# GpSimd instruction stream in the fast path's edge-sum pass: a small scratch write placed among the indirect row gathers

A Trainium2 kernel in raw Bass, reviewed for correctness before it was run.

## The reference

~~~python
import numpy as np
import jax
import jax.numpy as jnp
def _softmax(x, axis=-1):
    return jax.nn.softmax(x, axis=axis)
def _gelu(x):
    return jax.nn.gelu(x, approximate=True)
def _silu(x):
    return jax.nn.silu(x)
def _sigmoid(x):
    return jax.nn.sigmoid(x)
def _layernorm(x, axis=-1, eps=1e-05):
    m = jnp.mean(x, axis=axis, keepdims=True)
    v = jnp.var(x, axis=axis, keepdims=True)
    return (x - m) / jnp.sqrt(v + eps)
def _scatter_add(tgt, idx, src, axis=0):
    return tgt.at[idx].add(src)
def _segment_sum(src, seg, n):
    return jax.ops.segment_sum(src, seg, n)
kernel_name = 'mk_gnn_preln_d4_gnn_r8_c6f7a5'
def setup_inputs(seed: int=0):
    np.random.seed(seed)
    _w = jnp.asarray
    def _rec_inputs():
        import jax
        import jax.numpy as jnp
        _gk = jax.random.key(seed)
        x = -0.0001006 + 1 * jax.random.normal(jax.random.fold_in(_gk, 1), (6250, 96), jnp.float32)
        src = jax.random.randint(jax.random.fold_in(_gk, 2), (200000,), 0, 6250, jnp.int32)
        dst = jax.random.randint(jax.random.fold_in(_gk, 3), (200000,), 0, 6250, jnp.int32)
        _o = jnp.argsort(dst, stable=True)
        src = src[_o]
        dst = dst[_o]
        edge_attr_32 = 0.000196303 + 1.00016 * jax.random.normal(jax.random.fold_in(_gk, 12), (200000, 32), jnp.float32)
        return (x, src, dst, edge_attr_32)
    x, src, dst, edge_attr_32 = _rec_inputs()
    def _L0_gnn_setup():
        import jax, jax.numpy as jnp
        import numpy as np
        N_NODES = 6250
        N_EDGES = 100000
        D = 96
        N_LAYERS = 3
        key = jax.random.key(seed)
        ks = jax.random.split(key, 8)
        s = 1.0 / np.sqrt(D)
        x = jax.random.normal(ks[0], (N_NODES, D), dtype=jnp.float32)
        edge_index = jax.random.randint(ks[1], (2, N_EDGES), 0, N_NODES, dtype=jnp.int32)
        W_in = jax.random.normal(ks[2], (D, D), dtype=jnp.float32) * s
        b_in = jnp.zeros((D,), dtype=jnp.float32)
        gcn_W = jax.random.normal(ks[3], (N_LAYERS, D, D), dtype=jnp.float32) * s
        gcn_b = jnp.zeros((N_LAYERS, D), dtype=jnp.float32)
        W_out = jax.random.normal(ks[4], (D, D), dtype=jnp.float32) * s
        b_out = jnp.zeros((D,), dtype=jnp.float32)
        return {'x': x, 'edge_index': edge_index, 'W_in': W_in, 'b_in': b_in, 'gcn_W': gcn_W, 'gcn_b': gcn_b, 'W_out': W_out, 'b_out': b_out}
    _L0_gnn_all = _L0_gnn_setup()
    _L0_gnn_in = {k: v for k, v in _L0_gnn_all.items() if k in ('W_in', 'b_in', 'gcn_W', 'gcn_b', 'W_out', 'b_out')}
    del _L0_gnn_all
    def _L1_gnn_setup():
        import jax, jax.numpy as jnp
        import numpy as np
        N = 6250
        E = 100000
        D = 96
        def _gcn_conv(x, W, b, src, dst, norm, n):
            h = x @ W
            msg = h[src] * norm[:, None]
            out = jax.ops.segment_sum(msg, dst, num_segments=n)
            return out + b
        key = jax.random.key(seed)
        ks = jax.random.split(key, 6)
        scale = 1.0 / np.sqrt(D)
        return {'x': jax.random.normal(ks[0], (N, D), jnp.float32), 'edge_index': jax.random.randint(ks[1], (2, E), 0, N, dtype=jnp.int64), 'W1': jax.random.normal(ks[2], (D, D), jnp.float32) * scale, 'b1': jnp.zeros((D,), jnp.float32), 'a1': jnp.full((1,), 0.25, jnp.float32), 'W2': jax.random.normal(ks[3], (D, D), jnp.float32) * scale, 'b2': jnp.zeros((D,), jnp.float32)}
    _L1_gnn_all = _L1_gnn_setup()
    _L1_gnn_in = {k: v for k, v in _L1_gnn_all.items() if k in ('W1', 'b1', 'a1', 'W2', 'b2')}
    del _L1_gnn_all
    def _L2_gnn_setup():
        import jax, jax.numpy as jnp
        import numpy as np
        N, E = (6250, 100000)
        ND, ED = (96, 32)
        def _gelu(x):
            return jax.nn.gelu(x, approximate=False)
        key = jax.random.key(seed)
        ks = jax.random.split(key, 16)
        s = lambda fan_in: 1.0 / np.sqrt(fan_in)
        inp = {'x': jax.random.normal(ks[0], (N, ND), jnp.float32), 'edge_index': jax.random.randint(ks[1], (2, E), 0, N, jnp.int32), 'edge_attr': jax.random.normal(ks[2], (E, ED), jnp.float32), 'mW1': jax.random.uniform(ks[3], (ND + ED, ND), jnp.float32, -s(ND + ED), s(ND + ED)), 'mb1': jnp.zeros((ND,), jnp.float32), 'mW2': jax.random.uniform(ks[4], (ND, ND), jnp.float32, -s(ND), s(ND)), 'mb2': jnp.zeros((ND,), jnp.float32), 'gW1': jax.random.uniform(ks[5], (ND + ED, ND), jnp.float32, -s(ND + ED), s(ND + ED)), 'gb1': jnp.zeros((ND,), jnp.float32), 'gW2': jax.random.uniform(ks[6], (ND, 1), jnp.float32, -s(ND), s(ND)), 'gb2': jnp.zeros((1,), jnp.float32), 'uW1': jax.random.uniform(ks[7], (2 * ND, ND), jnp.float32, -s(2 * ND), s(2 * ND)), 'ub1': jnp.zeros((ND,), jnp.float32), 'uW2': jax.random.uniform(ks[8], (ND, ND), jnp.float32, -s(ND), s(ND)), 'ub2': jnp.zeros((ND,), jnp.float32), 'ln_g': jnp.ones((ND,), jnp.float32), 'ln_b': jnp.zeros((ND,), jnp.float32)}
        return inp
    _L2_gnn_all = _L2_gnn_setup()
    _L2_gnn_in = {k: v for k, v in _L2_gnn_all.items() if k in ('mW1', 'mb1', 'mW2', 'mb2', 'gW1', 'gb1', 'gW2', 'gb2', 'uW1', 'ub1', 'uW2', 'ub2', 'ln_g', 'ln_b')}
    del _L2_gnn_all
    def _L3_gnn_setup():
        import jax, jax.numpy as jnp
        import numpy as np
        N_NODES = 6250
        N_EDGES = 100000
        D_MODEL = 96
        HEADS = 4
        key = jax.random.key(seed)
        ks = jax.random.split(key, 6)
        scale = 1.0 / np.sqrt(D_MODEL)
        return {'embeds': jax.random.normal(ks[0], (N_NODES, D_MODEL), dtype=jnp.float32), 'qW': jax.random.normal(ks[1], (D_MODEL, D_MODEL), dtype=jnp.float32) * scale, 'kW': jax.random.normal(ks[2], (D_MODEL, D_MODEL), dtype=jnp.float32) * scale, 'vW': jax.random.normal(ks[3], (D_MODEL, D_MODEL), dtype=jnp.float32) * scale, 'rows': jax.random.randint(ks[4], (N_EDGES,), 0, N_NODES, dtype=jnp.int32), 'cols': jax.random.randint(ks[5], (N_EDGES,), 0, N_NODES, dtype=jnp.int32)}
    _L3_gnn_all = _L3_gnn_setup()
    _L3_gnn_in = {k: v for k, v in _L3_gnn_all.items() if k in ('qW', 'kW', 'vW')}
    del _L3_gnn_all
    return {'x': x, 'src': src, 'dst': dst, 'edge_attr_32': edge_attr_32, 'L0_gnn_W_in': _L0_gnn_in['W_in'], 'L0_gnn_b_in': _L0_gnn_in['b_in'], 'L0_gnn_gcn_W': _L0_gnn_in['gcn_W'], 'L0_gnn_gcn_b': _L0_gnn_in['gcn_b'], 'L0_gnn_W_out': _L0_gnn_in['W_out'], 'L0_gnn_b_out': _L0_gnn_in['b_out'], 'L1_gnn_W1': _L1_gnn_in['W1'], 'L1_gnn_b1': _L1_gnn_in['b1'], 'L1_gnn_a1': _L1_gnn_in['a1'], 'L1_gnn_W2': _L1_gnn_in['W2'], 'L1_gnn_b2': _L1_gnn_in['b2'], 'L2_gnn_mW1': _L2_gnn_in['mW1'], 'L2_gnn_mb1': _L2_gnn_in['mb1'], 'L2_gnn_mW2': _L2_gnn_in['mW2'], 'L2_gnn_mb2': _L2_gnn_in['mb2'], 'L2_gnn_gW1': _L2_gnn_in['gW1'], 'L2_gnn_gb1': _L2_gnn_in['gb1'], 'L2_gnn_gW2': _L2_gnn_in['gW2'], 'L2_gnn_gb2': _L2_gnn_in['gb2'], 'L2_gnn_uW1': _L2_gnn_in['uW1'], 'L2_gnn_ub1': _L2_gnn_in['ub1'], 'L2_gnn_uW2': _L2_gnn_in['uW2'], 'L2_gnn_ub2': _L2_gnn_in['ub2'], 'L2_gnn_ln_g': _L2_gnn_in['ln_g'], 'L2_gnn_ln_b': _L2_gnn_in['ln_b'], 'L3_gnn_qW': _L3_gnn_in['qW'], 'L3_gnn_kW': _L3_gnn_in['kW'], 'L3_gnn_vW': _L3_gnn_in['vW']}
def reference(x, src, dst, edge_attr_32, L0_gnn_W_in, L0_gnn_b_in, L0_gnn_gcn_W, L0_gnn_gcn_b, L0_gnn_W_out, L0_gnn_b_out, L1_gnn_W1, L1_gnn_b1, L1_gnn_a1, L1_gnn_W2, L1_gnn_b2, L2_gnn_mW1, L2_gnn_mb1, L2_gnn_mW2, L2_gnn_mb2, L2_gnn_gW1, L2_gnn_gb1, L2_gnn_gW2, L2_gnn_gb2, L2_gnn_uW1, L2_gnn_ub1, L2_gnn_uW2, L2_gnn_ub2, L2_gnn_ln_g, L2_gnn_ln_b, L3_gnn_qW, L3_gnn_kW, L3_gnn_vW):
    import jax
    import jax.numpy as jnp
    def _L0_gnn_ref(x, edge_index, W_in, b_in, gcn_W, gcn_b, W_out, b_out):
        import jax, jax.numpy as jnp
        import numpy as np
        N_NODES = 6250
        N_EDGES = 100000
        D = 96
        N_LAYERS = 3
        N = x.shape[0]
        loop = jnp.arange(N, dtype=edge_index.dtype)
        row = jnp.concatenate([edge_index[0], loop])
        col = jnp.concatenate([edge_index[1], loop])
        deg = jax.ops.segment_sum(jnp.ones_like(col, dtype=x.dtype), col, num_segments=N)
        dinv = jnp.where(deg > 0, jax.lax.rsqrt(deg), 0.0)
        norm = (dinv[row] * dinv[col])[:, None]
        def gcn_conv(h, W, b):
            hw = h @ W.T
            msg = norm * hw[row]
            out = jax.ops.segment_sum(msg, col, num_segments=N)
            return out + b
        h = jax.nn.relu(x @ W_in.T + b_in)
        for l in range(N_LAYERS):
            h = h + jax.nn.relu(gcn_conv(h, gcn_W[l], gcn_b[l]))
        return h @ W_out.T + b_out
    def _L1_gnn_ref(x, edge_index, W1, b1, a1, W2, b2):
        import jax, jax.numpy as jnp
        import numpy as np
        N = 6250
        E = 100000
        D = 96
        def _gcn_conv(x, W, b, src, dst, norm, n):
            h = x @ W
            msg = h[src] * norm[:, None]
            out = jax.ops.segment_sum(msg, dst, num_segments=n)
            return out + b
        n = x.shape[0]
        loop = jnp.arange(n, dtype=edge_index.dtype)
        src = jnp.concatenate([edge_index[0], loop])
        dst = jnp.concatenate([edge_index[1], loop])
        ones = jnp.ones(src.shape[0], dtype=x.dtype)
        deg = jax.ops.segment_sum(ones, dst, num_segments=n)
        dinv = jnp.where(deg > 0, jax.lax.rsqrt(deg), 0.0)
        norm = dinv[src] * dinv[dst]
        h = _gcn_conv(x, W1, b1, src, dst, norm, n)
        h = jnp.where(h > 0, h, a1 * h)
        h = _gcn_conv(h, W2, b2, src, dst, norm, n)
        return h
    def _L2_gnn_ref(x, edge_index, edge_attr, mW1, mb1, mW2, mb2, gW1, gb1, gW2, gb2, uW1, ub1, uW2, ub2, ln_g, ln_b):
        import jax, jax.numpy as jnp
        import numpy as np
        N, E = (6250, 100000)
        ND, ED = (96, 32)
        def _gelu(x):
            return jax.nn.gelu(x, approximate=False)
        src, dst = (edge_index[0], edge_index[1])
        edge_input = jnp.concatenate([x[src], edge_attr], axis=-1)
        messages = _gelu(edge_input @ mW1 + mb1) @ mW2 + mb2
        gates = jax.nn.sigmoid(_gelu(edge_input @ gW1 + gb1) @ gW2 + gb2)
        aggregated = jax.ops.segment_sum(messages * gates, dst, num_segments=x.shape[0])
        combined = jnp.concatenate([x, aggregated], axis=-1)
        update = _gelu(combined @ uW1 + ub1) @ uW2 + ub2
        h = x + update
        mu = jnp.mean(h, axis=-1, keepdims=True)
        var = jnp.mean(jnp.square(h - mu), axis=-1, keepdims=True)
        return (h - mu) * jax.lax.rsqrt(var + 1e-05) * ln_g + ln_b
    def _L3_gnn_ref(embeds, qW, kW, vW, rows, cols):
        import jax, jax.numpy as jnp
        import numpy as np
        N_NODES = 6250
        N_EDGES = 100000
        D_MODEL = 96
        HEADS = 4
        nvar, d = embeds.shape
        dh = d // HEADS
        e = rows.shape[0]
        q = (embeds[rows] @ qW).reshape(e, HEADS, dh)
        k = (embeds[cols] @ kW).reshape(e, HEADS, dh)
        v = (embeds[cols] @ vW).reshape(e, HEADS, dh)
        scores = jnp.clip(jnp.einsum('ehd,ehd->eh', q, k), -10.0, 10.0)
        exp_s = jnp.exp(scores)
        norms = jax.ops.segment_sum(exp_s, rows, num_segments=nvar)[rows]
        w = exp_s / (norms + 1e-08)
        res = jax.ops.segment_sum(w[:, :, None] * v, rows, num_segments=nvar).reshape(nvar, d)
        return embeds + res
    edge_index = jnp.stack([src, dst])
    h = jnp.maximum(_layernorm(x, axis=-1), 0.0)
    x = x + _L0_gnn_ref(h, edge_index, L0_gnn_W_in, L0_gnn_b_in, L0_gnn_gcn_W, L0_gnn_gcn_b, L0_gnn_W_out, L0_gnn_b_out)
    h = jnp.maximum(_layernorm(x, axis=-1), 0.0)
    x = x + _L1_gnn_ref(h, edge_index, L1_gnn_W1, L1_gnn_b1, L1_gnn_a1, L1_gnn_W2, L1_gnn_b2)
    h = jnp.maximum(_layernorm(x, axis=-1), 0.0)
    x = x + _L2_gnn_ref(h, edge_index, edge_attr_32, L2_gnn_mW1, L2_gnn_mb1, L2_gnn_mW2, L2_gnn_mb2, L2_gnn_gW1, L2_gnn_gb1, L2_gnn_gW2, L2_gnn_gb2, L2_gnn_uW1, L2_gnn_ub1, L2_gnn_uW2, L2_gnn_ub2, L2_gnn_ln_g, L2_gnn_ln_b)
    h = jnp.maximum(_layernorm(x, axis=-1), 0.0)
    x = x + _L3_gnn_ref(h, L3_gnn_qW, L3_gnn_kW, L3_gnn_vW, src, dst)
    return x
_drawn_inputs = setup_inputs
def setup_inputs(seed=0):
    import zlib
    import numpy as np
    out = dict(_drawn_inputs(seed))
    spreads = {'L0_gnn_b_in': (0.0, 0.1),
     'L0_gnn_gcn_b': (0.0, 0.1),
     'L0_gnn_b_out': (0.0, 0.1),
     'L1_gnn_b1': (0.0, 0.1),
     'L1_gnn_b2': (0.0, 0.1),
     'L2_gnn_mb1': (0.0, 0.1),
     'L2_gnn_mb2': (0.0, 0.1),
     'L2_gnn_gb1': (0.0, 2.0),
     'L2_gnn_ub1': (0.0, 0.429),
     'L2_gnn_ub2': (0.0, 0.1),
     'L2_gnn_ln_g': (1.0, 0.2),
     'L2_gnn_ln_b': (0.0, 0.1)}
    factors = {'L2_gnn_gW1': 8.0, 'L2_gnn_gW2': 8.0}
    for name, (base, spread) in spreads.items():
        noise = np.random.default_rng([zlib.crc32(name.encode()), seed]).standard_normal(out[name].shape)
        drawn = base * np.exp(spread * noise) if base else spread * noise
        out[name] = jnp.asarray(drawn.astype(out[name].dtype))
    for name, factor in factors.items():
        out[name] = (out[name] * factor).astype(out[name].dtype)
    return out
~~~

## The kernel before

This version passed the check below.

Parts that the change does not touch are left out, as marked.

~~~python
from contextlib import ExitStack
import numpy as np
import concourse.bass as bass
from concourse import mybir
F32 = mybir.dt.float32
BF16 = mybir.dt.bfloat16
F16 = mybir.dt.float16
I32 = mybir.dt.int32
ALU = mybir.AluOpType
ACT = mybir.ActivationFunctionType
AX_X = mybir.AxisListType.X
N = 6250
EDGES = 200000
D = 96
ED = 32
HEADS = 4
DH = D // HEADS
P = 128
TILES = -(-N // P)
NPAD = TILES * P
FULL = N // P
REST = N - FULL * P
GRP = 4
GROUPS = -(-TILES // GRP)
CH = P
U = 14
ITER = -(-EDGES // (CH * 2 * U))
STEPS = ITER * 2 * U
E = CH * STEPS
BATCHES = 2 * ITER
PADS = E - EDGES
assert PADS % (NPAD - N) == 0
EG = 4
UG = -(-U // EG)
PIECES = 4
BANKS = 7
assert U == 2 * BANKS
ROOM = 16
LEAD = 4
GATE_AT = 1
assert LEAD < BANKS
MW = D + 1
AW = D + HEADS
ACCS = 3
TRASH = P
AROWS = 50 * P
assert AROWS >= NPAD + TRASH
LAGS = 64
LISTS_FROM = 4
DHI = 20
GD = 8
WIN = 3 * P
SETS = 7
GRPS = TILES * P // GD
QG = GRPS // SETS
PER = P // GD
ROW = 392
KEYS = GD * TILES
SUB = 2
SUBS = GD // SUB
HOMES = 4
MARK = 4
assert PER // MARK == HOMES
START = 2
RUNS = PER * SUBS
KSTEP = SUB + 1
assert SUB * LAGS <= P
DEPTH = 4
assert QG * SETS == GRPS and QG <= P and E % ROW == 0
PARTS = 2
TOP_BITS = 14
ONE_BIT = float(1 << 23)
BOUNDED = ("W_in_T", "gcn_T0", "gcn_T1", "gcn_T2", "W_out_T", "L1_gnn_W1", "L1_gnn_W2")
HEADS_TOP, HEADS_UNIT = 4.0, 64.0
assert D * HEADS_TOP * HEADS_UNIT < 32768.0
HALF = (TILES + 1) // 2
DEEP = 6
assert TILES % DEEP == 1 and DEEP % 2 == 0
GW = 3 * D
BIASES = ["L0_gnn_b_in", "L0_gnn_b_out", "L1_gnn_b1", "L1_gnn_b2", "L2_gnn_mb1", "L2_gnn_gb1", "L2_gnn_mb2",
          "L2_gnn_ub1", "L2_gnn_ub2", "L2_gnn_ln_g", "L2_gnn_ln_b"]
WEIGHTS = ["W_in_T", "gcn_T0", "gcn_T1", "gcn_T2", "W_out_T", "L1_gnn_W1", "L1_gnn_W2", "mW1_x", "gW1_x",
           "L2_gnn_mW2", "uW1_x", "uW1_a", "L2_gnn_uW2", "L3_gnn_qW", "L3_gnn_kW", "L3_gnn_vW"]
C_ID, C_TRI, C_IOTA = 0, P, 2 * P
C_BEFORE = C_IOTA + GRP * P
C_TRASH = C_BEFORE + P
C_GRP = C_TRASH + 1
C_BOUND = C_GRP + GROUPS
C_OPEN = C_BOUND + SETS
C_SPARE = C_OPEN + 1
C_W = C_SPARE + 1
ZERO_ROW = E + 1
CONVS = 5
GATE, ATTEND = CONVS, CONVS + 1
AHEAD = 3
FAST_STAGES = 4 + 4 * GROUPS + 1
HW = 32
SB = GRP * P
LAG = 3
SLOTS = 4
MT = 7
CHUNKS = TILES // MT
RING = 3
assert CHUNKS * MT == TILES
STEPS_A = [(b, (d,)) for b in range(GROUPS - 1) for d in range(TILES)]
STEPS_A += [(GROUPS - 1, tuple(range(MT * c + lo, MT * c + hi))) for c in range(CHUNKS) for lo, hi in ((0, GRP), (GRP, MT))]
FIRST_A = [b * TILES for b in range(GROUPS)] + [len(STEPS_A)]
assert MT - GRP <= GRP and (NPAD - (GROUPS - 1) * SB) * GRP <= SB
HIGH, LOW = float(np.exp(np.float32(10.0))), float(np.exp(np.float32(-10.0)))
# ... lines 110 to 121 left out
def build(nc, x, src, dst, row_heads, src_rows, dst_rows, edge_t, consts, weights, bias, gcn_b, scalars, gate_w, mg_edge, qk_w, out):
    def dram(name, shape, dt=F32):
        return nc.dram_tensor(name, shape, dt, kind="Internal").ap()
# ... lines 125 to 138 left out
    with ExitStack() as ctx:
        def sb(name, shape, dt=F32):
            return ctx.enter_context(nc.sbuf_tensor(name, shape, dt))
        def ps(name, shape, dt=F32):
            return ctx.enter_context(nc.psum_tensor(name, shape, dt))
        def sem(name):
            return ctx.enter_context(nc.semaphore(name))
        X = sb("X", [P, TILES, D])
        H = sb("H", [P, TILES, D])
        T = sb("T", [P, TILES, D])
        VA = sb("VA", [P, TILES * (D + AW)])
        V = VA[:, 0:TILES * D].rearrange("p (t f) -> p t f", t=TILES)
        AGG = VA[:, TILES * D:].rearrange("p (t f) -> p t f", t=TILES)
        KV = VA[:, 0:TILES * 2 * D].rearrange("p (t f) -> p t f", t=TILES)
        GA = sb("GA", [P, 2 * ROOM * (GW + 2 * D)])
        G = GA[:, 0:2 * U * GW].rearrange("p (h u f) -> p h u f", h=2, u=U)
        A = GA[:, 2 * U * GW:2 * U * (GW + 2 * D)].rearrange("p (h u f) -> p h u f", h=2, u=U)
        R = sb("R", [CH, 2, U, AW])
        Mr = sb("M", [CH, ROOM, AW])
        M = Mr[:, 0:U, :]
        EA = sb("EA", [P, 2, UG, CH])
# ... lines 160 to 169 left out
        flag = sb("flag", [P, 1], I32)
        small = sb("small", [CH, 4, U * HEADS])
        C = sb("C", [P, C_W])
        W_all = sb("W", [P, len(WEIGHTS), D])
        W = W_all[0:D, :, :]
        W_sums = W_all[0:MW, WEIGHTS.index("L2_gnn_mW2"), :]
        B = sb("B", [P, len(BIASES) + 3, D])
        gw2 = sb("gw2", [P, D])
        sc = sb("sc", [P, 2])
        BD = sb("BD", [P, EG, 2, D])
# ... lines 180 to 215 left out
        spread = ea_flat[:, 0:6 * TILES].rearrange("p (t k) -> p t k", k=6)
        s_flat = small[:, :, :].rearrange("p k u -> p (k u)")
        def sets(ap, at, n):
            return ap[0:QG, at:at + SETS * n].rearrange("p (s f) -> p s f", s=SETS)
# ... lines 220 to 296 left out
        heads_t = VA[:, after + P // 2 + GRP * D:after + P // 2 + GRP * D + SB]
        rec = small[:, 0, 0:GRP * HEADS].rearrange("p (t e) -> p t e", t=GRP)
        Wqk = W[:, 0:3, :].rearrange("p n f -> p (n f)")[:, 0:2 * P].rearrange("p (k f) -> p k f", k=2)
        p_tr = [ps(f"p_tr{k}", [P, 512]) for k in (0, 1)]
# ... lines 301 to 309 left out
        gates = p_mm[1][0:CH, D:D + U]
        half_bias = small[:, 2, 0:1]
        p_top = p_e[3]
        n_top = len(BOUNDED) + 1
# ... lines 314 to 515 left out
                for g in range(GROUPS):
                    sp.wait_ge(table_ready, (k - 1) * GROUPS + g + 1)
                    group = slice(GRP * g, min(GRP * g + GRP, TILES))
                    for to, of in tables:
                        sp.dma_start(by_tile(to)[:, group, :], of[:, group, :]).then_inc(table_stored, 16)
            def load_src(h, i, s):
                sp.dma_start(si[h][:, :], src_c[:, at_batch(i, h)]).then_inc(s[h], 16)
            def load_edges(h, i):
                if not first(i):
                    sp.wait_ge(edge_added, i * (2 * UG) + UG * (h - 1))
                passed(sp, sp_passed)
                sp.dma_start(EA[:, h, :, :], edge_t[:, bass.ds(i * (2 * UG) + UG * h, UG), :]
                             ).then_inc(edge_landed[h], 16)
            def sum_pass():
                def load_batch(k):
                    if k >= 2:
                        sp.wait_ge(edge_product, k - 1)
                    sp.dma_start(EA[:, k % 2, :, :], edge_t[:, UG * k:UG * (k + 1), :]).then_inc(edge_landed[k % 2], 16)
                load_batch(0)
                load_batch(1)
                sp.wait_ge(rows_cleared, 1)
                sp.dma_start(run_m[E:E + 2 * P, :].rearrange("(p k) f -> p k f", k=2), R[:, 1, 0:2, :]
                             ).then_inc(spares_stored, 16)
                for k in range(BATCHES):
                    if k + 2 < BATCHES:
                        load_batch(k + 2)
                    sp.wait_ge(sums_ready[k % 2], k // 2 + 1)
                    sp.dma_start(by_chunk(run_m[0:E, :])[:, U * k:U * (k + 1), :], R[:, k % 2, :, :]
                                 ).then_inc(sums_stored[k % 2], 16)
            def place_nodes():
                by_set = "(s q k) -> q s k"
                sp.wait_ge(nodes_counted, 1)
                sp.dma_start(node_deg.rearrange(by_set, s=SETS, k=GD), deg_n).then_inc(nodes_stored, 16)
                sp.dma_start(node_ends.rearrange(by_set, s=SETS, k=GD), ends_n).then_inc(nodes_stored, 16)
                sp.wait_ge(nodes_stored, 32)
                sp.dma_start(deg[:, :], node_deg.rearrange("(t p) -> p t", p=P), allow_slow_non_contiguous=True
                             ).then_inc(nodes_landed, 16)
                sp.wait_ge(nodes_landed, 16)
                sp.dma_start(ends[:, :], node_ends.rearrange("(t p) -> p t", p=P), allow_slow_non_contiguous=True
                             ).then_inc(nodes_landed, 16)
            def store_adjacency():
                def store(d, b):
                    sp.wait_ge(counts_moved, d * PER + PER)
                    passed(sp, sp_passed)
                    sp.dma_start(adj_v[bass.ds(d, 1), :, 0:TILES * P].rearrange("o p f -> (o p) f"), blk[b]
                                 ).then_inc(adj_stored[b], 16)
                tiles(sp, store, 0)
                for b in (0, 1):
                    sp.wait_ge(adj_stored[b], 16 * ((TILES + 1 - b) // 2))
            def load_blocks(n):
                m = n - 1
                def load(d, b, r):
                    for c, (lo, hi) in enumerate(((0, HALF), (HALF, TILES))):
                        if not isinstance(d, int) or m * TILES + d >= DEEP:
                            sp.wait_ge(block_used, d * 2 + (m * TILES * 2 + c + 1 - 2 * DEEP))
                        passed(sp, sp_passed)
                        sp.dma_start(blk[b][:, lo * P:hi * P], adj_v[bass.ds(d, 1), :, lo * P:hi * P].rearrange(
                            "o p f -> (o p) f")).then_inc(block_landed[b][c], 16)
                if m == 0:
                    sp.wait_ge(conv_ready, TILES)
                deep_tiles(load, sp, m)
            def scatter_pass(n, stored):
                key_rows = src_rows if n == ATTEND else dst_rows
                def lists(h, i):
                    load_src(h, i, lists_landed)
                    sp.dma_start(di[h][:, :], dst_c[:, at_batch(i, h)]).then_inc(lists_landed[h], 16)
                    sp.dma_start(krow[:, h, :, :], key_rows[at_batch(i, h), :].unsqueeze(0).to_broadcast((CH, U, CH))
                                 ).then_inc(krow_landed[h], 16)
                    if n == GATE:
                        load_edges(h, i)
                sp.wait_ge(table_stored, 16 * GROUPS * stored)
                if n:
                    sp.wait_ge(zeros_wanted, n)
                    clear_sums()
                lists(0, 0)
                lists(1, 0)
                def body(i):
                    for h in (0, 1):
                        sp.wait_ge(gathered[n][h], (i + 1) * (16 * U * (2 if n == ATTEND else 1)))
                        passed(sp, sp_passed)
                        sp.wait_ge(targets_ready, i * 2 + (1 + h + n * 2 * ITER))
                        passed(sp, sp_passed)
                        for a in range(ACCS):
                            wait(sp, scattered[n][a], i * (32 * acc_steps(a)) + 16 * acc_steps(a) * h)
                            passed(sp, sp_passed)
                        lists(h, i + 1)
                body(0)
                with sp.Fori(1, ITER - 1) as i:
                    body(i)
                for a in range(ACCS):
                    sp.wait_ge(scattered[n][a], 16 * acc_steps(a) * 2 * ITER)
                sp.wait_ge(comb_ready, 2 * ITER * (n + 1))
                for k, piece in enumerate(pieces):
                    for a, to in enumerate((scratch, g_flat, a_flat)):
                        sp.dma_start(to[:, 0:TILES * AW].rearrange("p (t f) -> p t f", t=TILES)[:, piece, :],
                                     by_tile(acc_d[a][0:NPAD, :])[:, piece, :]).then_inc(acc_landed[k], 16)
            def masks(m):
                b, c = m // CHUNKS, m % CHUNKS
                if m == 0:
                    sp.wait_ge(nodes_ready, FAST_STAGES)
                elif m < RING:
                    sp.wait_ge(nodes_free, 2)
                else:
                    sp.wait_ge(mask_ready, masked_through(m - RING))
                sp.dma_start(mk[m % RING][:, :, 0:across(b)],
                             adj_v[MT * c:MT * (c + 1), :, b * SB:b * SB + across(b)].rearrange("t p f -> p t f")
                             ).then_inc(mask_landed[m % RING], 16)
            def put_out(k):
                sp.wait_ge(out_ready, k + 1)
                full = slice(GRP * k, min(GRP * k + GRP, FULL))
                if full.stop > full.start:
                    sp.dma_start(by_tile(out[0:FULL * P, :])[:, full, :], X[:, full, :]).then_inc(out_stored, 16)
            def attention():
                for b in range(GROUPS):
                    for c in range(CHUNKS):
                        masks(b * CHUNKS + c)
                        if c == 5 and b:
                            put_out(b - 1)
                put_out(GROUPS - 1)
                sp.dma_start(out[FULL * P:N, :], X[0:REST, FULL, :]).then_inc(out_stored, 16)
                sp.wait_ge(out_stored, 16 * GROUPS)
            def way(fast):
                if fast:
                    store_adjacency()
                else:
                    sp.wait_ge(cleared, 1)
                    clear_sums(first=True)
                for n in range(CONVS):
                    if not fast:
                        put_tables(n + 1, (table, T))
                        scatter_pass(n, n + 1)
                    elif n:
                        load_blocks(n)
                k, stored = (1, 0) if fast else (CONVS + 1, CONVS)
                if fast:
                    sp.wait_ge(nodes_settled, 1)
                    sp.dma_start(sources, src_c).then_inc(sources_landed, 16)
                put_tables(k, (table_mg[:, 0:D], T), (table_mg[:, D:2 * D], V))
                if fast:
                    sum_pass()
                    sp.dma_start(Wqk, qk_w).then_inc(weights_landed, 16)
                    attention()
                    return
                scatter_pass(GATE, stored + 2)
                put_tables(k + 1, (table_q, T), (table_kv, KV))
                scatter_pass(ATTEND, stored + 4)
                for k, piece in enumerate(pieces):
                    sp.wait_ge(out_ready, k + 1)
                    full = slice(piece.start, min(piece.stop, FULL))
                    sp.dma_start(by_tile(out[0:FULL * P, :])[:, full, :], X[:, full, :]).then_inc(out_stored, 16)
                sp.dma_start(out[FULL * P:N, :], X[0:REST, FULL, :]).then_inc(out_stored, 16)
                sp.wait_ge(out_stored, 16 * (PIECES + 1))
            place_nodes()
            both_ways(sp, way)
        @block.gpsimd
        def _(pool):
            def gather(to, of, at, s):
                pool.indirect_dma_start(out=to, out_offset=None, in_=of,
                                        in_offset=bass.IndirectOffsetOnAxis(ap=at, axis=0)).then_inc(s, 16)
            pool.wait_ge(finds_wanted, 1)
            for k in range(SETS):
                gather(found[:, k, :], dst.rearrange("(r c) -> r c", c=ROW), row_i[:, k:k + 1], dst_found)
            pool.wait_ge(finds_wanted, 2)
            for k in range(SETS):
                gather(win_d[:, k, :], dst.unsqueeze(1), base_i[:, k:k + 1], dst_found)
            pool.wait_ge(finds_wanted, 3)
            for k in range(SETS):
                for j in range(SUBS):
                    n = k * SUBS + j
                    gather(win_s[:, k, j * P:(j + 1) * P], src.unsqueeze(1), runs_at[:, n:n + 1], sources_found)
            def add_biases():
                def add_bias(d):
                    pool.wait_ge(terms_added, d + 4)
                    if not isinstance(d, int):
                        passed(pool, pool_passed)
                    pair = T[:, bass.ds(d, 2), :]
                    bias_row = B[:, len(BIASES):len(BIASES) + 1, :].to_broadcast([P, 2, D])
                    pool.tensor_tensor(pair, pair, bias_row, ALU.add).then_inc(biased, 2)
                add_bias(0)
                with pool.Fori(1, (TILES - 3) // 2) as i:
                    add_bias(i * 2)
            def sum_pass():
                pool.wait_ge(sources_landed, 16)
                pool.wait_ge(table_stored, 16 * GROUPS * 2)
                for k in range(2 * ITER):
                    for j in range(U):
                        if j % 2 == 0:
                            wait(pool, hidden_ready, BANKS * (k - 2) + j // 2 + 1)
                        gather(G[0:CH, k % 2, j, 0:2 * D], table_mg, sources[:, U * k + j:U * k + j + 1],
                               rows_landed[k % 2][j // 2])
                pool.wait_ge(sums_ready[1], ITER)
                pool.indirect_dma_start(out=run_m, out_offset=bass.IndirectOffsetOnAxis(ap=open_at[:, 0:1], axis=0),
                                        in_=R[:, 1, U - 1, :], in_offset=None, compute_op=ALU.add).then_inc(open_added, 16)
                pool.wait_ge(nodes_landed, 32)
                for h in (0, 1):
                    pool.wait_ge(sums_stored[h], 16 * ITER)
                pool.wait_ge(open_added, 16)
                for t in range(TILES):
                    gather(AGG[:, t, :], run_m, ends[:, t:t + 1], ends_landed[t // GRP])
            def scatter_pass(n, stored):
                def gathers(h, i):
                    if not first(i):
                        pool.wait_ge(gathered_used[h], i + n * ITER)
                    pool.wait_ge(lists_landed[h], (i + (n * ITER + 1)) * 32)
                    passed(pool, pool_passed)
                    of = table if n < CONVS else table_mg if n == GATE else table_q
                    for j in range(U):
                        gather(G[0:CH, h, j, 0:of.shape[1]], of, si[h][:, j:j + 1], gathered[n][h])
                        if n == ATTEND:
                            gather(G[0:CH, h, j, D:3 * D], table_kv, di[h][:, j:j + 1], gathered[n][h])
                def scatters(h, i):
                    pool.wait_ge(comb_ready, i * 2 + (1 + h + n * 2 * ITER))
                    passed(pool, pool_passed)
                    for j in range(U):
                        a = j % ACCS
                        before = i * (32 * acc_steps(a)) + 16 * (h * acc_steps(a) + j // ACCS)
                        if not isinstance(before, int) or before > 0:
                            pool.wait_ge(scattered[n][a], before)
                            passed(pool, pool_passed)
                        pool.indirect_dma_start(out=acc_d[a],
                                                out_offset=bass.IndirectOffsetOnAxis(ap=ai[h][:, j:j + 1], axis=0),
                                                in_=R[:, h, j, :], in_offset=None,
                                                compute_op=ALU.add).then_inc(scattered[n][a], 16)
                pool.wait_ge(table_stored, 16 * GROUPS * stored)
                pool.wait_ge(zeros_landed, 16 * ACCS * (n + 1))
                gathers(0, 0)
                gathers(1, 0)
                scatters(0, 0)
                with pool.Fori(1, ITER) as i:
                    gathers(0, i)
                    scatters(1, i + (-1))
                    gathers(1, i)
                    scatters(0, i)
                scatters(1, ITER - 1)
            def attention():
                pool.wait_ge(gelu_wanted, 1)
                pool.memset(Vt[:, :, :, DH + 1:], 0.0).then_inc(values_cleared, 1)
                pool.tensor_copy(ident_b, C[:, C_ID:C_ID + P]).then_inc(values_cleared, 1)
                pool.drain()
                pool.memset(Vt[:, :, :, DH:DH + 1], 1.0).then_inc(values_cleared, 1)
                for g in range(GROUPS):
                    n_t = len(tiles_of(g))
                    group = slice(GRP * g, GRP * g + n_t)
                    pool.wait_ge(scaled_ready, g + 1)
                    pool.tensor_tensor(H[:, group, :], H[:, group, :], B[:, BIASES.index("L2_gnn_ln_g"), :].unsqueeze(1)
                                       .to_broadcast([P, n_t, D]), ALU.mult).then_inc(weighted, 1)
                for g in range(GROUPS):
                    group = slice(GRP * g, GRP * g + len(tiles_of(g)))
                    pool.wait_ge(nodes_ready, FAST_STAGES + g)
                    op = pool.tensor_tensor(X[:, group, :], X[:, group, :], H[:, group, :], ALU.add)
                op.then_inc(nodes_free, 1)
                for n in range(len(STEPS_A)):
                    for pair in (0, 1):
                        e = slot[n % SLOTS][:, 2 * pair:2 * pair + 2, 0:cols_of(n)]
                        pool.wait_ge(exps_ready, 3 * n + 2 * pair + 1)
                        pool.tensor_scalar(e, e, HIGH, LOW, ALU.min, ALU.max).then_inc(clipped, 1)
            def way(fast):
                if fast:
                    add_biases()
                    sum_pass()
                    attention()
                else:
                    pool.memset(zeros, 0.0).then_inc(cleared, 1)
                    pool.wait_ge(hT_ready, 2 * GROUPS)
                    for n in range(CONVS):
                        scatter_pass(n, n + 1)
                    scatter_pass(GATE, CONVS + 2)
                    scatter_pass(ATTEND, CONVS + 4)
            both_ways(pool, way)
        @block.tensor
        def _(pe):
            pe.wait_ge(inputs_landed, 16 * n_inputs)
            pe.wait_ge(consts_landed, 32)
            ident = C[:, C_ID:C_ID + P]
            at = {}
            def turn_limits(step):
                pe.wait_ge(flags_ready, (2, 3, 4)[step])
                if step == 0:
                    mm = pe.matmul(p_top[0:n_top, 0:D], limits[0:D, 0:n_top], ident[0:D, 0:D], start=True, stop=True)
                elif step == 1:
                    mm = pe.matmul(p_top[0:1, P:P + n_top], limits[0:n_top, n_top:n_top + 1], ident[0:n_top, 0:n_top],
                                   start=True, stop=True)
                else:
                    mm = pe.matmul(p_top[:, 2 * P:2 * P + 4], C[0:1, C_TRI:C_TRI + P], limits[0:1, 2:6], start=True,
                                   stop=True)
                mm.then_inc(flags_summed, 1)
            def first_layer():
                def turn(g):
                    pe.wait_ge(nodes_ready, g + 1)
                    wait(pe, hT_ready, g - 1)
                    for t in tiles_of(g):
                        o = (t - GRP * g) * P
                        mm = pe.transpose(p_tr[g % 2][0:D, o:o + P], H[:, t, :], ident)
                    mm.then_inc(turned, 1)
                turn(0)
                for g in range(GROUPS):
                    if g + 1 < GROUPS:
                        turn(g + 1)
                    if g >= GROUPS - 2:
                        turn_limits(g - (GROUPS - 2))
                    wait(pe, product_used, g - 1)
                    pe.wait_ge(hT_ready, g + 1)
                    pe.matmul(p_mm[g % 2][0:D, 0:across(g)], W[:, WEIGHTS.index("W_in_T"), :], hT[:, g % 2, 0:across(g)],
                              start=True, stop=True).then_inc(product, 1)
            def second_layer(listed):
                pe.wait_ge(product_used, GROUPS)
                for g in range(GROUPS):
                    wait(pe, product_used, at["mm"] - 1)
                    for t in tiles_of(g):
                        o = t - GRP * g
                        mm = pe.matmul(p_mm[at["mm"] % 2][:, o * D:(o + 1) * D], hT_all[:, t * P:(t + 1) * P],
                                       W[:, WEIGHTS.index("gcn_T0"), :], start=True, stop=True)
                    mm.then_inc(product, 1)
                    at["mm"] += 1
                    wait(pe, hT_ready, at["turn"] + g - 1)
                    for t in tiles_of(g):
                        o = t - GRP * g
                        mm = pe.transpose(p_tr[g % 2][:, o * D:(o + 1) * D], hT_all[:, t * P:(t + 1) * P], ident[0:D, 0:D])
                    mm.then_inc(turned, 1)
                    if listed and g >= GROUPS - SETS:
                        turn_lists(g - (GROUPS - SETS))
                at["turn"] += GROUPS
            first_layer()
            pe.wait_ge(flags_ready, 1)
            pe.matmul(p_e[2][:, 0:1], C[0:CH, C_TRI + P - 1:C_TRI + P].to_broadcast((CH, P)), flags[:, 2:3],
                      start=True, stop=True).then_inc(flags_summed, 1)
            turn_limits(2)
            def degrees():
                counts = p_e[0][:, 0:TILES]
                def count(i, h, first=False, last=False):
                    pe.wait_ge(onehot_ready, i * 2 + (1 + h))
                    for j in range(U):
                        mm = pe.matmul(counts, lo_bits[h][:, j, :], hi_bits[h][:, j, 0:TILES],
                                       start=first and j == 0, stop=last and j == U - 1)
                    mm.then_inc(onehot_used, 1)
                count(0, 0, first=True)
                count(0, 1)
                with pe.Fori(1, ITER - 1) as i:
                    count(i, 0)
                    count(i, 1)
                count(ITER - 1, 0)
                count(ITER - 1, 1, last=True)
                pe.wait_ge(deg_ready, 1)
                pe.matmul(p_e[1][:, 0:TILES], C[:, C_TRI:C_TRI + P], deg[:, :], start=True, stop=True)
                pe.matmul(p_e[2][:, 0:TILES], C[:, C_TRI + P - 1:C_TRI + P].to_broadcast((P, P)), deg[:, :],
                          start=True, stop=True).then_inc(cum_ready, 1)
            def turn_lists(s):
                pe.wait_ge(lists_ready, s + 1)
                for k in (2 * s, 2 * s + 1):
                    wait(pe, lists_kept, k - 3)
                    of = (src_lo, keys)[k % 2][:, s, :]
                    for c in range(SUBS):
                        mm = pe.matmul(p_e[k % 4][:, c * QG:(c + 1) * QG], of[:, c * P:(c + 1) * P], ident_h[0:QG, 0:QG],
                                       start=True, stop=True)
                    mm.then_inc(lists_turned, 1)
            def count_pairs():
                pe.wait_ge(parts_ready, GROUPS)
                pe.wait_ge(lists_kept, 2 * SETS)
                def conv(d, b, tiles_in):
                    for s in tiles_in:
                        mm = pe.matmul(p_tr[b][:, 0:PARTS * D], blk[b][:, s * P:(s + 1) * P],
                                       parts[:, s, :, :].rearrange("p k f -> p (k f)"), start=s == 0, stop=s == TILES - 1)
                        if s == 0:
                            pe.matmul(p_tr[b][:, 0:PARTS * D], ident_h,
                                      parts[:, bass.ds(d, 1), :, :].rearrange("p o k f -> p (o k f)"), start=False, stop=False)
                        if s == TILES - 1:
                            mm.then_inc(conv_ready, 1)
                def count(d, b):
                    for g in range(PER):
                        if g == START and not first(d):
                            pe.wait_ge(counts_moved, d * PER)
                            pe.wait_ge(conv_used, d + (-1))
                        if g % MARK == 0:
                            pe.wait_ge(hots_ready, d * (PER // MARK) + (g // MARK + 1))
                        wait(pe, counts_moved, d * PER + (g + 1 - DEPTH))
                        to = p_e[g % DEPTH][:, 0:KEYS].rearrange("p (s n) -> p s n", n=GD)
                        done = range(*(-(-TILES * max(k, 0) // (PER - START)) for k in (g - START, g - START + 1)))
                        for c in range(SUBS):
                            if not first(d):
                                conv(d + (-1), 1 - b, done[c:c + 1])
                            r = g % MARK * SUBS + c
# ... lines 897 to 1196 left out
        def _(act):
# ... lines 1198 to 1355 left out
            def gate(n, to):
                act.wait_ge(logit_ready, n + 1)
                act.activation(to, small[:, 0, 0:U], ACT.Sigmoid, bias=sc[0:CH, 1:2]).then_inc(gate_ready, 1)
            def sum_pass():
                def gate_of(n):
                    act.wait_ge(logit_ready, n + 1)
                    act.activation(gates, small[:, 0, 0:U], ACT.Tanh, bias=half_bias, scale=0.5).then_inc(gate_ready, 1)
                for n in range(BATCHES):
                    h = n % 2
# ... lines 1365 to 1373 left out
            def scatter_pass(n):
                base = n * 2 * ITER
                def body(i):
                    for h in (0, 1):
                        if n == GATE:
                            act.wait_ge(edge_added, i * (2 * UG) + (h + 1) * UG)
                            act.activation(gmg[h], gmg[h], ACT.Gelu).then_inc(gelu_done, 1)
                            gate(i * 2 + h, small[:, 1, 0:U])
                        if n == ATTEND:
                            act.wait_ge(score_ready, i * 2 + (1 + h))
                            act.activation(M[:, :, D:AW], small[:, 1, :].rearrange("p (u e) -> p u e", u=U),
                                           ACT.Exp).then_inc(exp_ready, 1)
                        act.wait_ge(combined, i * 2 + (1 + h + base))
# ... lines 1387 to 1480 left out
        def _(dve):
# ... lines 1482 to 1907 left out
            def gated(n, hid, row, gate):
                dve.tensor_tensor(M[:, :, 0:D], hid[:, :, D:2 * D],
                                  row.unsqueeze(1).to_broadcast([CH, U, D]), ALU.mult)
                dve.drain()
                dve.tensor_reduce(small[:, 0, 0:U], M[:, :, 0:D], AX_X, ALU.add).then_inc(logit_ready, 1)
                dve.wait_ge(gate_ready, n + 1)
                dve.tensor_tensor(M[:, :, 0:D], hid[:, :, 0:D], gate.unsqueeze(2).to_broadcast([CH, U, D]), ALU.mult)
                return dve.tensor_copy(M[:, :, D:MW], gate.unsqueeze(2))
            def sum_pass():
# ... lines 1917 to 1919 left out
                for n in range(BATCHES):
# ... lines 1921 to 1926 left out
                    dve.drain()
                    dve.tensor_reduce(small[:, 0, 0:U], M[:, :, 0:D], AX_X, ALU.add).then_inc(logit_ready, 1)
                    dve.wait_ge(gate_ready, n + 1)
                    dve.scalar_tensor_tensor(out=M[:, :, 0:D], in0=gates.unsqueeze(2).to_broadcast([CH, U, D]), scalar=1.0,
# ... lines 1931 to 1960 left out
            def leaders(n, i, h):
# ... lines 1962 to 1972 left out
                dve.drain()
                dve.tensor_reduce(small[:, 2, 0:U], stmp, AX_X, ALU.max)
                dve.tensor_scalar(small[:, 3, 0:U], key[:, :], C[0:CH, C_TRASH:C_TRASH + 1], -1.0, ALU.subtract,
                                  ALU.mult)
                dve.drain()
                dve.tensor_tensor(small[:, 2, 0:U], small[:, 2, 0:U], small[:, 3, 0:U], ALU.mult)
                dve.drain()
                dve.tensor_tensor(ai[h][:, :], small[:, 2, 0:U], key[:, :], ALU.add).then_inc(targets_ready, 1)
            def attend(i, h):
                q, k, v = (G[0:CH, h, :, c * D:(c + 1) * D] for c in range(3))
                dve.tensor_tensor(M[:, :, 0:D], q, k, ALU.mult)
                dve.drain()
                dve.tensor_reduce(small[:, 0, :].rearrange("p (u e) -> p u e", u=U),
                                  M[:, :, 0:D].rearrange("p u (e f) -> p u e f", e=HEADS), AX_X, ALU.add)
                dve.drain()
                dve.tensor_scalar(small[:, 1, :], small[:, 0, :], 10.0, -10.0, ALU.min,
                                  ALU.max).then_inc(score_ready, 1)
                dve.wait_ge(exp_ready, i * 2 + (1 + h))
# ... lines 1991 to 2005 left out
            def scatter_pass(n):
                dve.wait_ge(table_stored, 16 * GROUPS * (n + 1 if n < CONVS else CONVS + 2 if n == GATE else CONVS + 4))
                def body(i):
                    for h in (0, 1):
# ... lines 2010 to 2014 left out
                        elif n == GATE:
                            add_edges(i, h)
                            dve.wait_ge(gelu_done, i * 2 + (1 + h))
                            op = gated(i * 2 + h, gmg[h], gw2[0:CH, :], small[:, 1, 0:U])
                        else:
                            op = attend(i, h)
# ... lines 2021 to 2192 left out
def kernel(**inputs):
# ... lines 2194 to 2222 left out
    for name, v in arrays.items():
        v = np.ascontiguousarray(v)
        feed[f"in_{name}"] = v
        args.append(nc.dram_tensor(f"in_{name}", v.shape, mybir.dt.from_np(v.dtype), kind="ExternalInput").ap())
    args.append(nc.dram_tensor("out_x", (N, D), F32, kind="ExternalOutput").ap())
# ... lines 2228 to 2231 left out
~~~

## The change

In the fast path's `sum_pass`, the GpSimd queue issues fourteen indirect gathers of `table_mg` rows per batch, two per bank. The change puts one very small Pool compute instruction after each pair of gathers, so that the stream is not an unbroken run of indirect DMAs. It writes a zero into a single cell of `small` that this pass does not use, so the sums, semaphores and output should be unaffected.

~~~diff
--- before.py
+++ after.py
@@ -702,8 +702,10 @@
                         if j % 2 == 0:
                             wait(pool, hidden_ready, BANKS * (k - 2) + j // 2 + 1)
                         gather(G[0:CH, k % 2, j, 0:2 * D], table_mg, sources[:, U * k + j:U * k + j + 1],
                                rows_landed[k % 2][j // 2])
+                        if j % 2:
+                            pool.memset(small[0:1, 3, 0:1], 0.0)
                 pool.wait_ge(sums_ready[1], ITER)
                 pool.indirect_dma_start(out=run_m, out_offset=bass.IndirectOffsetOnAxis(ap=open_at[:, 0:1], axis=0),
                                         in_=R[:, 1, U - 1, :], in_offset=None, compute_op=ALU.add).then_inc(open_added, 16)
                 pool.wait_ge(nodes_landed, 32)
~~~

## The check

The check is the build for the chip, then a run in the instruction-level simulator with its race detector on. The run must end, and the outputs must be finite and agree with the reference within bounds. The ways it can end:

A. it passes
B. a data race: two accesses to the same memory (SBUF, PSUM or DRAM) that nothing orders, a PSUM bank conflict among them
C. a semaphore race: a wait that different increments can meet, or an increment or clear that is not ordered with a wait and can change what the wait sees
D. deadlock or hang: instructions wait on each other for ever, whether the build finds the cycle, the simulator stops, or the run times out
E. NaN or inf turns up in an output or on the way
F. wrong values: finite, but they differ from the reference by more than the check allows
G. a read of memory that was never written or still holds another tile's data, or an access out of bounds
H. the build refuses the kernel: no space, an operand or instruction that the hardware rules do not allow, or a check of the builder such as low-precision accumulation
I. the chip stops the program with an error

## The review, before the run

The only new instruction is `pool.memset(small[0:1, 3, 0:1], 0.0)`. It carries no increment and adds no wait. With U = 14 and BATCHES = 112 it runs 7 times per batch, 784 times in all.

**Other users of the cell.** `small` is [128, 4, 56] fp32, and the cell is flat column 168 of partition 0.
- In the fast sum pass DVE writes `small[:, 0, 0:U]` (columns 0 to 13) and ACT reads it.
- `half_bias` is `small[:, 2, 0:1]`, column 112.
- `rec` in attention is `small[:, 0, 0:16]`.
- `small[:, 3, 0:U]` appears by name only in `leaders`, whose shown target and semaphore belong to the slow `scatter_pass`. `small[:, 1, ...]` belongs to the slow gate and attend code.

None of these meets column 168 on the fast path.

**Early aliases.** `s_flat` covers all 224 columns, and its users are left out. 224 is four times SETS * GD, which fits node lists such as `deg_n` and `ends_n`. If they live there, SP stores them in `place_nodes` and waits `nodes_stored` 32 before it enters `way`. Pool reaches the first memset only after `pool.wait_ge(table_stored, 16 * GROUPS * 2)`, which SP's later table stores raise. Those reads are ordered before the memset. DVE's own list building should also precede the tables, but that code is not visible.

**Semaphores.** `rows_landed[k % 2][j // 2]` still receives two gathers per bank and batch. The wait `BANKS * (k - 2) + j // 2 + 1` is unchanged. No count moves, and nothing new can block, so there is no new deadlock or semaphore race.

**Gather buffers.** G is rewritten two batches later behind `hidden_ready`. The memset touches neither G, `sources` nor `table_mg`.

**Legality and values.** A [1, 1] fp32 memset in SBUF on GpSimd starts at partition 0 and at a multiple of 4 bytes. It touches no PSUM. The value is never read on this path and is finite. The added time is small for 784 one-element instructions.

**Least trusted place: the memset against itself.** Consecutive memsets write the same four bytes with only two indirect DMA issues between them, and no drain. The wait on `hidden_ready` does not join them: it follows gathers of batch k-2, and `wait` appears to do nothing for k < 2. Only Pool program order separates the writes.

On the machine this is harmless. The Trainium skill's "GPSIMD Engine Reference" gives partitions 0 to 15 to one core, which starts an instruction after finishing its share of the previous one. The cross-core hazard described there concerns reading what another core wrote. Both writes also store zero.

The question is whether the race detector accepts write-after-write on one engine. The visible code points both ways.
- `attention` has `pool.drain()` before a second memset of Vt, although the columns are disjoint. That hints at caution about Pool writes.
- PE accumulates into one PSUM region back to back with no wait.
- `gated` writes `M[:, :, 0:D]` and then `M[:, :, D:MW]` with no drain, so interleaved same-engine writes were accepted if that path was ever run.
- The loop over X in `attention` increments only on its last op, so in-order completion on Pool is relied on.
- The shown DVE drains mostly guard a read of a value just written, and nothing reads this cell.

In-order completion makes a pass somewhat more likely, but a detector that demands a drain for any same-engine overlap would report the second memset.

Chances: A 53%, B 40%, C 1%, D 1%, E 1%, F 1%, G 1%, H 1%, I 1%.
Forecast: A

## The result

The version failed with a data race.

~~~text
RaceCondition: Single-core race (core 0)
WRITE(small) without proper synchronization with prior op WRITE(small) which is Pool instruction #73, but this WRITE is only synchronized with Pool instructions through #70.
Prior Instruction I-2675 :  PL Memset out=[dt.float32@small_set+168:[[224, 1], [1, 1]]] mode=Const constant=0 
Current Instruction I-2682 :  PL Memset out=[dt.float32@small_set+168:[[224, 1], [1, 1]]] mode=Const constant=0 
~~~

## The repair

A later version passed the same check. Against the failing version:

~~~diff
--- before.py
+++ after.py
@@ -698,19 +698,20 @@
                 pool.wait_ge(sources_landed, 16)
                 pool.wait_ge(table_stored, 16 * GROUPS * 2)
                 for k in range(2 * ITER):
                     for j in range(U):
                         if j % 2 == 0:
                             wait(pool, hidden_ready, BANKS * (k - 2) + j // 2 + 1)
                         gather(G[0:CH, k % 2, j, 0:2 * D], table_mg, sources[:, U * k + j:U * k + j + 1],
                                rows_landed[k % 2][j // 2])
                         if j % 2:
-                            pool.memset(small[0:1, 3, 0:1], 0.0)
+                            m = 2 * U * (GW + 2 * D) + BANKS * k + j // 2
+                            pool.memset(GA[:, m:m + 1], 0.0)
                 pool.wait_ge(sums_ready[1], ITER)
                 pool.indirect_dma_start(out=run_m, out_offset=bass.IndirectOffsetOnAxis(ap=open_at[:, 0:1], axis=0),
                                         in_=R[:, 1, U - 1, :], in_offset=None, compute_op=ALU.add).then_inc(open_added, 16)
                 pool.wait_ge(nodes_landed, 32)
                 for h in (0, 1):
                     pool.wait_ge(sums_stored[h], 16 * ITER)
                 pool.wait_ge(open_added, 16)
                 for t in range(TILES):
                     gather(AGG[:, t, :], run_m, ends[:, t:t + 1], ends_landed[t // GRP])
~~~

## Why

The fault is the one added instruction, `pool.memset(small[0:1, 3, 0:1], 0.0)`. It names the same four bytes on every trip: partition 0, flat column 3 * 56 = 168. The tool prints exactly that operand for both instructions, `small_set+168:[[224, 1], [1, 1]]`. Each pass of the sum loop writes the cell 7 times per batch. Over 112 batches that makes 784 writes to one address.

Nothing shown orders one of these writes after the one before it. Between two memsets the Pool stream holds two `gather` calls and one `wait(pool, hidden_ready, BANKS * (k - 2) + j // 2 + 1)`.

- The memset carries no `then_inc`, so no semaphore signals its own completion.
- The gathers increment `rows_landed`, which Pool does not wait on in this loop.
- For k = 0 and k = 1 the awaited `hidden_ready` value is at most 7 * (1 - 2) + 6 + 1 = 0. A wait for zero or less is already met, so it orders nothing, whether or not the helper emits it.
- From k = 2 the wait, judged by its count (the lines that raise `hidden_ready` are left out), concerns rows gathered two batches earlier. It says nothing of the memset issued two gathers ago.
- There is no `pool.drain()` in the loop.

The second write therefore follows the first only by place in the Pool queue. The detector does not take that as synchronization. It says the prior write is Pool instruction #73, while the current one "is only synchronized with Pool instructions through #70". Pool's known progress stops before the earlier memset, and the bytes overlap, so it reports a write-after-write race.

The repair keeps the memset and gives each trip its own address. `m = 2 * U * (GW + 2 * D) + BANKS * k + j // 2` starts at 28 * 480 = 13440, which is exactly where `A` ends inside `GA`. The offset `BANKS * k + j // 2` takes each value from 0 to 7 * 111 + 6 = 783 once. The last column is 14223, below the 2 * 16 * 480 = 15360 columns of `GA`. No two memsets share a byte, so no order between them is needed.

That removes the conflict itself and does not merely silence the report. No wait, drain or semaphore was added. The widening from partition `0:1` to all partitions is not what removes this race. Distinct columns at partition 0 alone should do (not run), as should a `pool.drain()` before each memset (not run).

The evidence does not settle which wait gave Pool its knowledge through #70. It does not show whether other left-out lines use column 168 of `small`. The tool names only this pair of Pool writes and no other engine.

## On a chip

Probably no harm on a chip: both writes store the same zero, and no visible line of the fast path reads the cell. The Trainium skill's "GPSIMD Engine Reference" gives partition 0 to a single Q7 core, which starts its next instruction only after finishing its share of the last. This rests on that page and the visible code; no chip run is shown.

## The review in hindsight

The review named the cause and chose another letter. Its "Least trusted place" is the exact pair the tool reports, and it states that "Only Pool program order separates the writes." It then went wrong at "In-order completion makes a pass somewhat more likely".

The evidence weighed for A did not settle the question. The two writes in `gated` cover `M[:, :, 0:D]` and `M[:, :, D:MW]`, which share no byte. The PE example concerns another engine, whose matmuls complete in program order by the skill's PSUM page. The increment on the last op of the X loop shows that a signal may cover earlier Pool work for whoever waits on it. It does not show that a later Pool instruction is ordered without a wait.

The useful check was to look for any same-engine rewrite of the same bytes in the passing kernel with nothing in between. The visible code holds none on Pool or DVE. `leaders` drains before it rewrites `small[:, 2, 0:U]`, `gated` has a drain and the `gate_ready` wait before `M[:, :, 0:D]` is written again, and the Pool scatters wait on `scattered` before the next accumulate into the same buffer. That habit, with 784 unguarded writes to one cell, pointed to B.

## What to carry to other kernels

When an instruction is added inside a loop, compare its output address with its own previous trip, even if the value is a dummy that nobody reads. The race detector reported two writes of the same constant from one engine because queue order alone did not count as synchronization. Either give each trip its own bytes, as the passing repair does, and check the range against the buffer and against every other access to those bytes, or order the trips. Code that passes by writing disjoint bytes is no evidence that overlapping writes are allowed.
